# A change to a kernel

A Trainium2 kernel in raw Bass. Each change is traced through the code before it is run; then its result is given, and at the end why.

## The inputs

The reference program's inputs, by name, type and shape:

~~~text
L0_attn_x: float32 [8, 512, 128]
L0_attn_proj_mat: float32 [8, 128]
L0_attn_Wq: float32 [128, 128]
L0_attn_bq: float32 [128]
L0_attn_Wk: float32 [128, 128]
L0_attn_bk: float32 [128]
L0_attn_Wv: float32 [128, 128]
L0_attn_bv: float32 [128]
L0_attn_Wo: float32 [128, 128]
L0_attn_bo: float32 [128]
L0_ffn_W1: float32 [8, 128, 512]
L0_ffn_b1: float32 [8, 512]
L0_ffn_W2: float32 [8, 512, 128]
L0_ffn_b2: float32 [8, 128]
L0_ffn_Wr: float32 [128, 8]
L0_ffn_br: float32 [8]
~~~

## The kernel

This version passes the check below. Parts that the changes do not touch are left out, as marked.

~~~python
import math
from contextlib import ExitStack
import concourse.bass as bass
from concourse import mybir
F32 = mybir.dt.float32
U32 = mybir.dt.uint32
BF16 = mybir.dt.bfloat16
F16 = mybir.dt.float16
ALU = mybir.AluOpType
ACT = mybir.ActivationFunctionType
AX = mybir.AxisListType
P = 128
BATCH, LEN = 8, 512
LT = LEN // P
TILES = BATCH * LT
HEADS, DH = 16, 8
HG = 4
G = HEADS // HG
PADH = P // G
FEAT = 128
SPL = 3
PADW = PADH + DH
STK = SPL * SPL * DH
EXP, HID, HT = 8, 512, 4
UC = 1024
UNITS = 2 * HG * G * LEN // UC
# ... lines 27 to 33 stand in the diff
MAGIC = 12582912.0
# ... lines 35 to 37 left out
MAGIC_LAST = 0.5 - 1.0 / 256
TOPK = 2
ROWS = BATCH * LEN
REGION = ROWS + P
XW = P + 3
N_TILES = 72
UNROLL = 8
RING_X = UNROLL
QUAD = UNROLL // 2
AHEAD = 2
# ... lines 48 to 55 stand in the diff
    return sum((x in POOL_SQ) == pool for x in range(u))
def build(nc, x, proj, Wq, bq, Wk, bk, Wv, bv, Wo, bo, W1, b1, W2, b2, Wr, br,
          c_ident, c_negi, c_mask, c_iota, c_base, c_tile, c_tri, c_tok, c_pad, out):
    parts_dram = nc.dram_tensor("parts_dram", [BATCH, 2, SPL, P, LEN], BF16).ap()
    routed_dram = nc.dram_tensor("routed_dram", [(EXP + 1) * REGION, XW], F32).ap()
# ... lines 61 to 64 left out
    with ctx:
        def sb(name, shape, dt=F32):
            return ctx.enter_context(nc.sbuf_tensor(name, shape, dt))
        def sem(name):
            return ctx.enter_context(nc.semaphore(name))
        ident = sb("ident", [P, P])
# ... lines 71 to 76 left out
        wo_perm = sb("wo_perm", [P, P])
# ... lines 78 to 84 left out
        bo_bc = sb("bo_bc", [P, P])
# ... lines 86 to 92 stand in the diff
        base = sb("base", [P, EXP])
        base_0 = sb("base_0", [P, EXP])
# ... lines 95 to 100 stand in the diff
        xr_T = sb("xr_T", [P, LEN])
# ... lines 102 to 108 left out
        slot_k = sb("slot_k", [P, TOPK, LT, EXP])
# ... lines 110 to 116 stand in the diff
        warm = sb("warm", [P, LT])
        x_all = sb("x_all", [P, TILES, P])
        x_in = sb("x_in", [P, LT, P])
# ... lines 120 to 127 stand in the diff
        kvT = sb("kvT", [P, 2, FEAT])
# ... lines 129 to 134 left out
        mv = sb("mv", [P, LT, 2])
# ... lines 136 to 163 stand in the diff
        rstd_f = take(BATCH * LT).rearrange("p (r t) -> p r t", r=BATCH)
        shift_f = take(BATCH * LT).rearrange("p (r t) -> p r t", r=BATCH)
        ang = ctx.enter_context(nc.psum_tensor("ang", [P, 3, UC], F32))
        misc = ctx.enter_context(nc.psum_tensor("misc", [P, 2, 512], F32))
        banks = [ang[:, i // 2, (i % 2) * 512:(i % 2) * 512 + 512] for i in range(6)] + \
# ... lines 169 to 175 stand in the diff
            "angles", "rounded", "reduced", "sines", "sq_v", "sq_p",
            "xT_mm", "xT_ev", "q_mm", "q_ev", "k_mm", "k_ev", "v_mm", "v_ev", "split", "parts_out",
            "kvT_mm", "kvT_ev", "kv_mm", "kv_ev", "c_mm", "c_ev", "out_mm", "out_ev", "wo_mm",
# ... lines 179 to 192 stand in the diff
        block = ctx.enter_context(nc.Block())
        def wait(eng, name, per, b, off):
            sm = s[name] if isinstance(name, str) else name
            if isinstance(b, int):
                if per * b + off > 0:
                    eng.wait_ge(sm, per * b + off)
            else:
                eng.wait_ge(sm, b * per + off)
        def hold(eng, name, per, b, off):
            wait(eng, name, per, b, off)
            if not isinstance(b, int):
                eng.sem_inc(s["held"], 1)
        def back(i, r, n):
            return (i, r - n) if r >= n else (i - 1, r - n + UNROLL)
        def dense(pads):
            return pads.rearrange("p n (a w) -> p n a w", a=HG)[:, :, :, 0:DH]
        tile8 = [P, LT, EXP]
        def over(v, shape):
            return v.broadcast_to(shape)
# ... lines 212 to 227 left out
            eng.tensor_tensor(f, f, p[:, 0, :], ALU.subtract).then_inc(s["split"], 1)
            hold(eng, "split", 6, b, n + 1)
            eng.tensor_copy(p[:, 1, :], f).then_inc(s["split"], 1)
            wait(eng, "split", 6, b, n + 2)
            eng.tensor_tensor(p[:, 2, :], f, p[:, 1, :], ALU.subtract).then_inc(s["split"], 1)
# ... lines 233 to 238 left out
        def _(sp):
# ... lines 240 to 275 left out
            for dst, src in ((iota[:, :], c_iota.partition_broadcast(P)), (base[:, :], c_base.partition_broadcast(P)),
                             (base_0[:, :], c_base.partition_broadcast(P)), (tile_no[:, :], c_tile.partition_broadcast(P)),
                             (tri[:, :], c_tri), (pad_rows[:, :], c_pad)):
                sp.dma_start(dst, src).then_inc(s["wload"], 16)
# ... lines 280 to 307 stand in the diff
                    hold(sp, "y_at_ok", TOPK, i, r // QUAD + 1 - TOPK)
                    hold(sp, "xb_ok", UNROLL, i, r + 1 - RING_X)
                sp.dma_start(xg[:, r, :], routed_dram[bass.ds(row, P), :]).then_inc(x_in_sem[r], 16)
# ... lines 311 to 316 stand in the diff
            for r in range(UNROLL):
                sp.wait_ge(y_sem[r], 16 * N_TILES // UNROLL)
# ... lines 319 to 327 left out
        def _(pe):
# ... lines 329 to 352 left out
            for i in (1, 2):
                mm = pe.transpose(raw_bank[1][:, (i - 1) * P:i * P], w_raw[:, i, :], ident[:, :])
# ... lines 355 to 357 left out
            pe.wait_ge(s["negi_in"], 16)
# ... lines 359 to 365 stand in the diff
                    pe.wait_ge(s["raw_ev"], 2)
# ... lines 367 to 397 left out
            def reduce_turns(b, ph, u):
                wait(pe, "rounded", UNITS, b, u + 1)
                for t in range(2):
                    mm = pe.matmul(ang[:, slot(ph, u), t * 512:(t + 1) * 512], negi[:, :],
                                   turns[:, u % 2, t * 512:(t + 1) * 512], start=False, stop=True,
                                   skip_group_check=True)
                mm.then_inc(s["reduced"], 1)
# ... lines 405 to 451 left out
            def wo_product(b):
                wait(pe, "out_ev", 1, b, 1)
                for t in range(LT):
                    mm = pe.matmul(misc[:, 1, t * P:(t + 1) * P], outT[:, t * P:(t + 1) * P], woT[:, :],
                                   start=True, stop=True)
                mm.then_inc(s["wo_mm"], 1)
            def rows_T(b, *free):
                wait(pe, "xn_ok", 1, b, 1)
                wait(pe, *free)
                for t in range(LT):
                    mm = pe.transpose(misc[:, 1, t * P:(t + 1) * P], rows_s[:, t, 0:P], ident[:, :])
                mm.then_inc(s["xr_mm"], 1)
            def logits(b, *free):
                wait(pe, "xr_ev", 1, b, 1)
                wait(pe, *free)
                for t in range(LT):
                    mm = pe.matmul(misc[:, 1, t * EXP:(t + 1) * EXP], xr_T[:, t * P:(t + 1) * P], wr_s[:, :],
                                   start=True, stop=True)
                mm.then_inc(s["lg_mm"], 1)
            def ranks(b, *free):
                wait(pe, "picked", 1, b, 1)
                wait(pe, *free)
                o = misc[:, 1, :]
                n = LT * EXP
                pe.matmul(o[:, 0:n], tri[:, :], picks[:, :], start=True, stop=False, skip_group_check=True)
                for t in range(1, LT):
                    pe.matmul(o[:, t * EXP:n], ones_b[:, :], picks[:, 0:n - t * EXP],
                              start=False, stop=False, skip_group_check=True)
                for t in range(LT):
# ... lines 481 to 486 stand in the diff
                for u in range(UNITS):
# ... lines 488 to 493 stand in the diff
                        x_T(b + 1, *(("q_ev", 1, b, 1) if first else ("v_ev", 1, b, 1)))
# ... lines 495 to 498 left out
                    if u == 2 and not first:
                        out_product(b - 1, 3, 0)
# ... lines 501 to 516 stand in the diff
                        kv_turn(b)
# ... lines 518 to 532 left out
            first_heads(2)
# ... lines 534 to 576 stand in the diff
                mm.then_inc(s["h_t"], 1)
            def second_layer(i, r):
                wait(pe, "h_e", UNROLL, i, r + 1)
                wait(pe, "y_e", UNROLL, i, r - 1)
                for j in range(HT):
                    mm = pe.matmul(y_bank[r % 2][:, 0:P], hidT[:, r % 2, j * P:(j + 1) * P],
                                   w_now[:, r % W_RING, AT_W2 + j * P:AT_W2 + (j + 1) * P],
                                   start=(j == 0), stop=(j == HT - 1))
# ... lines 585 to 599 stand in the diff
            def out_evac(b):
                wait(act, "out_mm", HG, b, HG)
                wait(act, "c_ev", 1, b, 1)
                wait(act, "wo_mm", 1, b, 0)
                act.activation(outT[:, :], misc[:, 1, :], ACT.Identity, bias=c_sum[:, :]).then_inc(s["out_ev"], 1)
# ... lines 605 to 612 left out
            def sines(b, ph, u):
# ... lines 614 to 621 left out
                act.activation(f[:, 1, :], a, ACT.Sin, scale=TWO_PI / 2).then_inc(s["sines"], 1)
# ... lines 623 to 628 stand in the diff
                for t in range(LT):
                    ins = act.activation(rows_s[:, t, 0:P], y[:, t, :], ACT.Identity,
                                         bias=shift[:, t:t + 1], scale=rstd[:, t:t + 1])
                ins.then_inc(s["xn_ok"], 1)
            act.dma_start(ident[:, :], c_ident).then_inc(s["k_in"], 16)
            act.dma_start(x_in[:, :, :], x_rows[0]).then_inc(s["xin_in"], 16)
            for dst, src in ((bqk[0:1, :], bk.unsqueeze(0)), (bqk[1:2, :], bq.unsqueeze(0))):
# ... lines 636 to 641 stand in the diff
            proj_evac(0, 0, 1)
            proj_evac(0, 1, 0)
            act.wait_ge(s["sel_mm"], 1)
            for half in range(2):
                at = slice(half * LEN // 2, (half + 1) * LEN // 2)
                act.activation(stk[:, 0, 0, :, at], sel_out[0:STK, :, at], ACT.Copy).then_inc(s["sel_ev"], 1)
            def body(b, ph):
# ... lines 649 to 654 stand in the diff
                        normalize(b - 1)
                    if u in (6, 7) and not last:
                        proj_evac(b + 1, u - 6, 1)
                    if u == 8 and not first:
# ... lines 659 to 681 stand in the diff
                               experts[:, bass.ds(x_e, 1), :].rearrange("p a n -> p (a n)"), ACT.Copy)\
                    .then_inc(s["w_ok"], 1)
            def gates(i, q):
                at = slice(q * QUAD, (q + 1) * QUAD)
                wait(act, "gap_ok", TOPK, i, q + 1)
                wait(act, "y_e", UNROLL, i, (q - 1) * QUAD)
                act.activation(gate[:, at, :], gap[:, at, :], ACT.Sigmoid, scale=2.0).then_inc(s["gate_ok"], 1)
                wait(act, "gate_ok", TOPK, i, q + 1)
            def scale_input(i, r):
                if r % QUAD == 0:
                    gates(i, r // QUAD)
                wait(act, "xb_ok", UNROLL, i, r + 1)
                x_b = xb[:, r % W_RING, :]
# ... lines 695 to 702 stand in the diff
                        scale_input(*back(i, r, 1))
# ... lines 704 to 713 left out
        def _(dve):
            dve.memset(zero_t[:, :], 0.0).then_inc(s["consts"], 1)
            dve.memset(minus_2[:, :], -2.0)
            dve.memset(minus_half[:, :], -0.5)
# ... lines 718 to 723 stand in the diff
            def permuted(w, bank, col):
# ... lines 725 to 739 left out
            dve.tensor_scalar(bqk_t[:, :], raw_bank[0][:, P:P + 2], TURN, None, ALU.mult).then_inc(s["raw_ev"], 1)
# ... lines 741 to 819 left out
                                  over(br_bc[:, :].unsqueeze(1), tile8), ALU.add).then_inc(s["lg_ok"], 1)
# ... lines 821 to 844 left out
            def residual(b):
                wait(dve, "wo_mm", 1, b, 1)
                dve.wait_ge(s["bo_ok"], BATCH)
                dve.wait_ge(s["wload"], 16 * N_WLOADS)
                xb = x_all[:, b * LT:(b + 1) * LT, :] if isinstance(b, int) else x_all[:, bass.ds(b * LT, LT), :]
                dve.tensor_tensor(y[:, :, :], misc[:, 1, :].rearrange("p (t d) -> p t d", t=LT), xb, ALU.add)\
# ... lines 851 to 857 stand in the diff
            def body(b, ph):
                first = isinstance(b, int) and b == 0
                last = isinstance(b, int) and b == BATCH - 1
                for u in range(UNITS):
# ... lines 862 to 867 stand in the diff
                    for step, piece in (() if first else AFTER_ROUND):
# ... lines 869 to 873 left out
                        square(b, u - 2)
# ... lines 875 to 880 stand in the diff
                        late_setup()
# ... lines 882 to 892 left out
            sequences(body)
# ... lines 894 to 936 stand in the diff
                dve.tensor_copy(xgT[:, r % 2, :], xT_bank[r % 2][:, 0:P]).then_inc(s["xT_e"], 1)
            def relu(i, r):
                wait(dve, "h_t", UNROLL, i, r + 1)
# ... lines 940 to 966 left out
            def output(i, r):
                wait(dve, "y_t", UNROLL, i, r + 1)
                wait(dve, "xbg_ok", UNROLL, i, r + 1)
                wait(dve, y_sem[r], 16, i, 0)
# ... lines 971 to 982 stand in the diff
                        if r == AHEAD:
# ... lines 984 to 1003 left out
        def _(pool):
# ... lines 1005 to 1012 left out
            def rsqrt(per, n, base):
                wait(pool, "ln_aggr", per, n, base + 1)
                pool.tensor_tensor(rstd[:, :], mv[:, :, 1], eps_t[:, :], ALU.add).then_inc(s["ln_eps"], 1)
                wait(pool, "ln_eps", per, n, base + 1)
                pool.tensor_tensor(shift[:, :], zero_t[:, :], mv[:, :, 0], ALU.subtract)
                pool.tensor_tensor(rstd[:, :], rstd[:, :], half_t[:, :], ALU.pow).then_inc(s["ln_pow"], 1)
                wait(pool, "ln_pow", per, n, base + 1)
                pool.tensor_tensor(shift[:, :], shift[:, :], rstd[:, :], ALU.mult).then_inc(s["ln_shift"], 1)
# ... lines 1021 to 1055 left out
            def slots_of_picks(b):
                wait(pool, "slot_ok", 1, b, 1)
# ... lines 1058 to 1077 stand in the diff
                wait(pool, "y_e", UNROLL, i, r + 1 - W_RING)
                pool.tensor_tensor(xb[:, r % W_RING, :], xg[:, r % RING_X, 0:P], w_now[:, r % W_RING, AT_B2:AT_B1],
# ... lines 1080 to 1086 stand in the diff
                        hold(pool, "y_e", UNROLL, j, q + 1)
# ... lines 1088 to 1134 left out
~~~

## The check

Each version is built for the chip and then run in the instruction-level simulator with its race detector on. The run must end, and the outputs must be finite and agree with the reference within bounds. A version can fail by a data race, a semaphore race, a deadlock, NaN or inf, wrong values, a read of memory that it has not written, or a refusal by the build. The simulator fills memory that was never written with NaN and refuses most reads of bytes that still belong to an earlier tile.

## Change 1, to the kernel above

~~~diff
--- before.py
+++ after.py
@@ -27,7 +27,7 @@
 HALF = UNITS // 2
 RING = 3
 KV_STEP = [4, 5, 6, 7, 8, 9, 10, 11]
-N_WLOADS = 14
+N_WLOADS = 12
 N_SETUP = 8
 POOL_SQ = (1, 3, 4, 6, 8, 10, 12)
 TURN = 1.0 / (2.0 * math.pi * math.sqrt(DH))
@@ -48,8 +48,11 @@
 SEND_LAG = 3
 AT_W2, AT_B2, AT_B1 = HID, 2 * HID, 2 * HID + P
 WROW = AT_B1 + HT
-EARLY = HG * G * LEN // 2 // WROW
 W_RING = 4
+EARLY_TILES = 40
+EARLY_BATCHES = 6
+BIAS_E = EXP // 2
+ADDS_ON_DVE = 24
 def slot(phase, u):
     return (UNITS * phase + u) % RING
 def before(u, pool):
@@ -86,7 +89,6 @@
         pr = sb("pr", [STK, 3, FEAT])
         prb = sb("prb", [STK, 3, FEAT], BF16)
         proj_stk = sb("proj_stk", [STK, FEAT], BF16)
-        sel = sb("sel", [P, SPL, G, STK], BF16)
         wr_s = sb("wr_s", [P, EXP])
         br_bc = sb("br_bc", [P, EXP])
         iota = sb("iota", [P, EXP])
@@ -95,6 +97,7 @@
         tile_no = sb("tile_no", [P, N_TILES])
         tri = sb("tri", [P, P], F16)
         ones_b = sb("ones_b", [P, P], F16)
+        part_32 = sb("part_32", [P, 1])
         pad_rows = sb("pad_rows", [P, XW])
         rows_s = sb("rows_s", [P, LT, XW])
         ends_u = sb("ends_u", [P, EXP], U32)
@@ -110,7 +113,6 @@
         slots = sb("slots", [P, TOPK, LT], U32)
         b1_raw = sb("b1_raw", [EXP * HT, P])
         b1_s = sb("b1_s", [P, EXP * HT])
-        b2_s = sb("b2_s", [EXP, P])
         eps_t = sb("eps_t", [P, LT])
         half_t = sb("half_t", [P, LT])
         zero_t = sb("zero_t", [P, LT])
@@ -120,8 +122,10 @@
         xT = sb("xT", [P, LEN])
         qk_f = sb("qk_f", [P, 2, LEN])
         parts = sb("parts", [P, 2, SPL, LEN], BF16)
-        weights_mem = sb("weights_mem", [P, EXP * WROW])
-        stk = weights_mem[0:STK, 0:HG * G * LEN].bitcast(BF16).rearrange("p (s a g n) -> p s a g n", s=2, a=HG, g=G)
+        stk = sb("stk", [STK, 2, HG, G, LEN], BF16)
+        experts = sb("experts", [P, EXP, WROW])
+        n_sel = SPL * G * STK
+        sel = experts[:, 0, 0:n_sel // 2].bitcast(BF16).rearrange("p (i g r) -> p i g r", i=SPL, g=G)
         v_pad = sb("v_pad", [P, LT, G, HG * PADW])
         turns = sb("turns", [P, 2, UC], F16)
         feats = sb("feats", [P, HALF, 2, UC])
@@ -136,28 +140,35 @@
         rstd = sb("rstd", [P, LT])
         shift = sb("shift", [P, LT])
         fflat = feats[:, :, :, :].rearrange("p a b c -> p (a b c)")
-        experts = weights_mem[:, :].rearrange("p (e n) -> p e n", e=EXP)
         free_at = [0]
         def take(n):
             free_at[0] += n
             return fflat[:, free_at[0] - n:free_at[0]]
+        fflat_early = HALF // 2 * 2 * UC
         w_now = take(W_RING * WROW).rearrange("p (r n) -> p r n", r=W_RING)
         xg = take(RING_X * XW).rearrange("p (r n) -> p r n", r=RING_X)
         xb = take(W_RING * P).rearrange("p (r n) -> p r n", r=W_RING)
         xgT = take(2 * P).rearrange("p (r n) -> p r n", r=2)
         hidT = take(2 * HID).rearrange("p (r n) -> p r n", r=2)
-        y_row = take(UNROLL * P).rearrange("p (r n) -> p r n", r=UNROLL)
         first_pick = take(UNROLL).rearrange("p (r n) -> p r n", r=UNROLL)
         spare = take(UNROLL).rearrange("p (r n) -> p r n", r=UNROLL)
         gap = take(UNROLL).rearrange("p (r n) -> p r n", r=UNROLL)
         gate = take(UNROLL).rearrange("p (r n) -> p r n", r=UNROLL)
         y_at = take(UNROLL).rearrange("p (r n) -> p r n", r=UNROLL).bitcast(U32)
-        ended = take(N_TILES * EXP).rearrange("p (i e) -> p i e", i=N_TILES)
+        assert free_at[0] <= fflat_early
+        y_row = take(UNROLL * P).rearrange("p (r n) -> p r n", r=UNROLL)
         assert free_at[0] >= BATCH * TOPK * LEN
-        tiles_f = take(4 * EXP).rearrange("p (k e) -> p k e", k=4)
-        tab_f = take(6 * N_TILES).rearrange("p (k i) -> p k i", k=6)
-        tab_row = take(N_TILES).bitcast(U32)
-        tab_e = take(N_TILES).bitcast(U32)
+        tflat = qk_f[:, :, :].rearrange("p s n -> p (s n)")
+        table_at = [0]
+        def cut(n):
+            table_at[0] += n
+            return tflat[:, table_at[0] - n:table_at[0]]
+        ended = cut(EARLY_TILES * EXP).rearrange("p (i e) -> p i e", i=EARLY_TILES)
+        tiles_f = cut(8 * EXP).rearrange("p (k e) -> p k e", k=8)
+        e_f, start_f, row_f = (cut(EARLY_TILES) for _ in range(3))
+        e_w, spare_f = (cut(N_TILES) for _ in range(2))
+        tab_row, tab_e = (cut(N_TILES).bitcast(U32) for _ in range(2))
+        bias_part = (xT[:, :], x_in[:, :, :].rearrange("p t d -> p (t d)"))
         y_back = fflat[:, 0:BATCH * TOPK * LEN].rearrange("p (r k t d) -> p r k t d", r=BATCH, k=TOPK, t=LT)
         stats_f = take(BATCH * LT * 6).rearrange("p (r t n) -> p r t n", r=BATCH, t=LT)
         mv_f = take(BATCH * LT * 2).rearrange("p (r t n) -> p r t n", r=BATCH, t=LT)
@@ -169,7 +180,7 @@
                 [misc[:, i, :] for i in range(2)]
         raw_bank = banks[4:6]
         sel_out = ang[:, 1:3, :].rearrange("p s (g n) -> p (s g) n", n=LEN)
-        xT_bank, h_bank, y_bank = banks[0:2], banks[2:4], banks[6:8]
+        xT_bank, h_bank, y_bank = banks[0:2], banks[2:4], banks[4:6]
         s = {n: sem(n) for n in (
             "k_in", "qv_in", "bias_in", "proj_in", "negi_in", "late_in", "wload", "xload", "xin_in", "v_zero", "consts",
             "raw_T", "raw_ev", "pad_ok", "setup", "sel_0", "sel_ok", "sel_mm", "sel_ev",
@@ -179,14 +190,13 @@
             "y_ok", "bo_ok", "ln_stat", "ln_aggr", "ln_eps", "ln_pow", "ln_shift", "xn_ok", "xr_mm", "xr_ev",
             "lg_mm", "lg_ok", "top_ok", "idx_ok", "no_ok", "off_ok", "hot_ok", "picked", "meta", "rk_mm", "slot_ok", "based",
             "slotk_ok", "slots_ok", "scattered", "pads_at", "pads_in", "rt", "tab_ok",
-            "w1_in", "b1_mm", "b1_ok", "b2_mm", "b2_ok", "gap_ok", "gate_ok", "xbg_ok",
+            "w1_in", "w2_in", "b1_in", "b2_in", "b1_mm", "b1_ok", "bp_mm", "bp_ev", "b2_mm", "b2_ok", "gap_ok", "gate_ok", "xbg_ok",
             "xT_t", "xT_e", "h_t", "h_e", "y_t", "y_e", "w_ok", "xb_ok", "pick1", "pick2", "y_at_ok",
             "sum2", "fin_stat", "fin_aggr", "fin_eps", "fin_rstd", "fin_shift", "stored",
             "fin_ok",
             "held",
         )}
         stk_in = [[sem(f"stk_in{side}{g}") for g in range(HG)] for side in range(2)]
-        w2_in = [sem(f"w2_in{part}") for part in range(2)]
         x_in_sem = [sem(f"x_tile_in{r}") for r in range(RING_X)]
         y_sem = [sem(f"y_sent{r}") for r in range(UNROLL)]
         y_in_sem = [sem(f"y_in{r}") for r in range(BATCH)]
@@ -280,28 +290,29 @@
             own = c_tok.rearrange("(q t) s c -> s q t c", t=LT)
             for q in range(LT):
                 sp.dma_start(rows_s[q * P // LT:(q + 1) * P // LT, :, P:P + 2], own[q]).then_inc(s["wload"], 16)
-            sp.dma_start(b1_raw[:, :], b1.rearrange("e (j p) -> (e j) p", p=P)).then_inc(s["wload"], 16)
-            sp.dma_start(b2_s[:, :], b2).then_inc(s["wload"], 16)
+            def load_second(lo, hi):
+                for x_e in range(lo, hi):
+                    sp.dma_start(experts[:, x_e, AT_W2:AT_B2].rearrange("p (j d) -> p j d", j=HT),
+                                 W2[x_e].rearrange("(j p) d -> p j d", p=P)).then_inc(s["w2_in"], 16)
+            def load_first(lo, hi):
+                sp.dma_start(experts[:, lo:hi, 0:HID], W1[lo:hi].rearrange("e d h -> d e h")).then_inc(s["w1_in"], 16)
             for b in range(1, BATCH - 1):
                 load_x(b + 1)
                 stack(b)
+                if b == 1:
+                    load_second(0, BIAS_E)
+                    sp.dma_start(experts[:, :, AT_B2:AT_B1], b2.unsqueeze(0).broadcast_to([P, EXP, P]))\
+                        .then_inc(s["b2_in"], 16)
+                if b == 2:
+                    load_second(BIAS_E, EXP)
+                if b in (3, 4):
+                    load_first((b - 3) * BIAS_E, (b - 2) * BIAS_E)
             stack(BATCH - 1)
             sp.dma_start(routed_dram[EXP * REGION:EXP * REGION + P, :], pad_rows[:, :]).then_inc(s["pads_in"], 16)
-            for part, (lo, hi) in enumerate(((0, EARLY), (EARLY, EXP))):
-                sp.wait_ge(s["angles"], UNITS * (BATCH - 1) + HALF * (part + 1))
-                for x_e in range(lo, hi):
-                    sp.dma_start(experts[:, x_e, AT_W2:AT_B2].rearrange("p (j d) -> p j d", j=HT),
-                                 W2[x_e].rearrange("(j p) d -> p j d", p=P)).then_inc(w2_in[part], 16)
-                sp.dma_start(experts[:, lo:hi, 0:HID], W1[lo:hi].rearrange("e d h -> d e h")).then_inc(s["w1_in"], 16)
-            sp.wait_ge(s["pads_at"], 1)
-            ends = nc.values_load_multi_w_load_instructions(
-                ends_u[0:1, :], engines=[mybir.EngineType.SP], min_val=0, max_val=EXP * REGION - P)[1]
-            for end in ends:
-                sp.dma_start(routed_dram[bass.ds(end, P), :], pad_rows[:, :]).then_inc(s["pads_in"], 16)
             sp.wait_ge(s["tab_ok"], 2)
             rows = entries(mybir.EngineType.SP, tab_row, 0, (EXP + 1) * REGION - P)
-            sp.wait_ge(s["scattered"], 16 * TOPK * TILES)
-            sp.wait_ge(s["pads_in"], 16 * (EXP + 1))
+            sp.wait_ge(s["scattered"], 16 * TOPK * LT * EARLY_BATCHES)
+            sp.wait_ge(s["out_mm"], HG * (BATCH - 1) + HG // 2)
             def load_tile(i, r, row):
                 if i:
                     hold(sp, "xT_t", UNROLL, i, r + 1 - RING_X)
@@ -311,6 +322,15 @@
             for r in range(UNROLL):
                 load_tile(0, r, rows[r])
             for i in range(1, N_TILES // UNROLL):
+                if i == EARLY_TILES // UNROLL:
+                    sp.wait_ge(s["pads_at"], 1)
+                    ends = nc.values_load_multi_w_load_instructions(
+                        ends_u[0:1, :], engines=[mybir.EngineType.SP], min_val=0, max_val=EXP * REGION - P)[1]
+                    for end in ends:
+                        sp.dma_start(routed_dram[bass.ds(end, P), :], pad_rows[:, :]).then_inc(s["pads_in"], 16)
+                    sp.wait_ge(s["tab_ok"], 4)
+                    sp.wait_ge(s["scattered"], 16 * TOPK * TILES)
+                    sp.wait_ge(s["pads_in"], 16 * (EXP + 1))
                 rows = entries(mybir.EngineType.SP, tab_row, i, (EXP + 1) * REGION - P)
                 for r in range(UNROLL):
                     load_tile(i, r, rows[r])
@@ -359,7 +379,10 @@
             def wo_turn():
                 pe.wait_ge(s["pad_ok"], 2)
                 pe.wait_ge(s["xT_ev"], 2)
-                pe.transpose(misc[:, 0, 0:P], wo_perm[:, :], ident[:, :]).then_inc(s["raw_T"], 1)
+                pe.transpose(misc[:, 0, 0:P], wo_perm[:, :], ident[:, :])
+                pe.wait_ge(s["b1_in"], 16)
+                pe.transpose(misc[:, 0, P:P + EXP * HT], b1_raw[:, :], ident[0:EXP * HT, 0:EXP * HT])\
+                    .then_inc(s["raw_T"], 1)
             def first_heads(i):
                 if i == 0:
                     pe.wait_ge(s["sel_ok"], 1)
@@ -481,6 +504,23 @@
                     mm = pe.matmul(o[:, n:n + EXP], ones_b[:, :], picks[:, t * EXP:(t + 1) * EXP],
                                    start=False, stop=(t == LT - 1), skip_group_check=True)
                 mm.then_inc(s["rk_mm"], 1)
+            def bias_partial(h, *free):
+                pe.wait_ge(s["w2_in"], 16 * EXP)
+                pe.wait_ge(s["b1_ok"], 1)
+                wait(pe, *free)
+                for x_e in range(h * BIAS_E, (h + 1) * BIAS_E):
+                    at = (x_e % BIAS_E) * P
+                    for j in range(HT):
+                        b1_col = b1_s[:, x_e * HT + j:x_e * HT + j + 1]
+                        mm = pe.matmul(misc[32 * j:32 * j + 32, 0, at:at + P], b1_col.broadcast_to([P, 32]),
+                                       experts[:, x_e, AT_W2 + j * P:AT_W2 + (j + 1) * P],
+                                       start=True, stop=True, skip_group_check=True)
+                mm.then_inc(s["bp_mm"], 1)
+            def bias_final(h, *free):
+                pe.wait_ge(s["bp_ev"], h + 1)
+                wait(pe, *free)
+                pe.matmul(misc[:, 1, :], part_32[:, :].broadcast_to([P, P]), bias_part[h], start=True, stop=True)\
+                    .then_inc(s["b2_mm"], 1)
             def body(b, ph):
                 first = isinstance(b, int) and b == 0
                 last = isinstance(b, int) and b == BATCH - 1
@@ -488,6 +528,8 @@
                     angles(b, ph, u)
                     if not (first and u == 0):
                         reduce_turns(b, ph, u - 1)
+                    if last and u in (0, 2):
+                        bias_partial(u // 2, *(("v_ev", 1, b, 1) if u == 0 else ("bp_ev", 1, 0, 1)))
                     if u == 0 and not first:
                         out_product(b - 1, 2, 0)
                     if u == 1 and not last:
@@ -501,16 +543,18 @@
                     if u == 3 and not first:
                         out_product(b - 1, 3, 1)
                     if u in KV_STEP:
-                        kv_product(b, KV_STEP.index(u), *(("raw_ev", 1, b, 3) if first else ("v_ev", 1, b, 1) if last
+                        kv_product(b, KV_STEP.index(u), *(("raw_ev", 1, b, 3) if first else ("bp_ev", 1, 0, 2) if last
                                                              else ("xT_ev", 1, b, 2)))
                     if u == 4 and not first:
                         wo_product(b - 1)
+                    if last and u in (6, 7):
+                        bias_final(u - 6, *(("y_ok", 1, b, 0) if u == 6 else ("b2_ok", 1, 0, 1)))
                     if u == 6 and not last:
                         project(0, 1, b + 1, *(("v_ev", 1, b, 1) if first else ("y_ok", 1, b, 0)))
                     if u == 7 and not last:
                         project(1, 1, b + 1, "k_ev", 1, b, 2)
                     if u == 8 and not first:
-                        rows_T(b - 1, *(("y_ok", 1, b, 0) if last else ("q_ev", 1, b, 2)))
+                        rows_T(b - 1, *(("b2_ok", 1, 0, 2) if last else ("q_ev", 1, b, 2)))
                     if u == 9 and not first:
                         logits(b - 1, "xr_ev", 1, b, 0)
                     if u == 12:
@@ -534,43 +578,18 @@
             pe.wait_ge(s["setup"], N_SETUP)
             sequences(body)
             e = BATCH
-            reduce_turns(e, e % RING, -1)
-            for hg in (2, 3):
-                for a in range(2):
-                    out_product(e - 1, hg, a)
-            wo_product(e - 1)
-            def expert_biases(lo, hi):
-                if lo == 0:
-                    pe.wait_ge(s["sines"], UNITS * BATCH)
-                    pe.transpose(banks[5][:, 0:EXP * HT], b1_raw[:, :], ident[0:EXP * HT, 0:EXP * HT])\
-                        .then_inc(s["b1_mm"], 1)
-                    pe.wait_ge(s["b1_ok"], 1)
-                for x_e in range(lo, hi):
-                    if x_e in (0, EARLY):
-                        part = (0, EARLY).index(x_e)
-                        pe.wait_ge(w2_in[part], 16 * (EARLY, EXP - EARLY)[part])
-                    o = banks[3 + x_e // 4][:, (x_e % 4) * P:(x_e % 4 + 1) * P]
-                    pe.matmul(o, ident[0:EXP, x_e:x_e + 1].broadcast_to([EXP, P]), b2_s[:, :],
-                              start=True, stop=False)
-                    for j in range(HT):
-                        mm = pe.matmul(o, b1_s[:, x_e * HT + j:x_e * HT + j + 1].broadcast_to([P, P]),
-                                       experts[:, x_e, AT_W2 + j * P:AT_W2 + (j + 1) * P],
-                                       start=False, stop=(j == HT - 1))
-                mm.then_inc(s["b2_mm"], 1)
-            expert_biases(0, EXP // 2)
-            rows_T(e - 1, "y_ok", 1, e, 0)
-            logits(e - 1, "xr_ev", 1, e, 0)
-            ranks(e - 1, "lg_ok", 1, e, 0)
-            expert_biases(EXP // 2, EXP)
-            pe.wait_ge(s["based"], BATCH)
             def x_turn(i, r):
                 wait(pe, x_in_sem[r % RING_X], 16, i, 16 * (r // RING_X) + 16)
                 wait(pe, "xT_e", UNROLL, i, r - 1)
+                if i == 0 and r < 2:
+                    pe.wait_ge(s["sines"], UNITS * BATCH - 1)
                 pe.transpose(xT_bank[r % 2][:, 0:P], xg[:, r % RING_X, 0:P], ident[:, :]).then_inc(s["xT_t"], 1)
             def first_layer(i, r):
                 wait(pe, "xT_e", UNROLL, i, r + 1)
                 wait(pe, "w_ok", UNROLL, i, r + 1)
                 wait(pe, "h_e", UNROLL, i, r - 1)
+                if i == 0 and r < 2:
+                    pe.wait_ge(s["sines"], UNITS * BATCH)
                 for j in range(HT):
                     mm = pe.matmul(h_bank[r % 2][:, j * P:(j + 1) * P], w_now[:, r % W_RING, j * P:(j + 1) * P],
                                    xgT[:, r % 2, :], start=True, stop=True)
@@ -585,15 +604,29 @@
                 mm.then_inc(s["y_t"], 1)
             def steps(i, head, tail):
                 for r in range(UNROLL):
+                    n = UNROLL * i + r
                     if not tail:
                         first_layer(i, r)
+                    if n == 0:
+                        wo_product(e - 1)
+                    if n == 6:
+                        rows_T(e - 1, "y_ok", 1, e, 0)
+                    if n == 8:
+                        logits(e - 1, "xr_ev", 1, e, 0)
+                    if n == 14:
+                        ranks(e - 1, "lg_ok", 1, e, 0)
                     if not (head and r < 1) and not (tail and r > 0):
                         second_layer(*back(i, r, 1))
                     if not tail and not (r >= UNROLL - 2 and isinstance(i, int)
                                          and i == N_TILES // UNROLL - 1):
                         x_turn(i, r + 2)
+            reduce_turns(e, e % RING, -1)
+            out_product(e - 1, 2, 0)
+            out_product(e - 1, 2, 1)
             x_turn(0, 0)
             x_turn(0, 1)
+            out_product(e - 1, 3, 0)
+            out_product(e - 1, 3, 1)
             tile_steps(steps)
         @block.scalar
         def _(act):
@@ -623,6 +656,10 @@
             def rows_evac(b):
                 wait(act, "xr_mm", 1, b, 1)
                 act.activation(xr_T[:, :], misc[:, 1, :], ACT.Copy).then_inc(s["xr_ev"], 1)
+            def bias_evac(h):
+                act.wait_ge(s["bp_mm"], h + 1)
+                act.wait_ge(s["v_mm"], BATCH)
+                act.activation(bias_part[h], misc[:, 0, :], ACT.Copy).then_inc(s["bp_ev"], 1)
             def normalize(b):
                 wait(act, "ln_shift", 1, b, 1)
                 wait(act, "scattered", 16 * TOPK * LT, b, 0)
@@ -636,6 +673,7 @@
                 act.dma_start(dst, src).then_inc(s["bias_in"], 16)
             act.dma_start(mask[:, :], c_mask).then_inc(s["proj_in"], 16)
             act.dma_start(negi[:, :], c_negi).then_inc(s["negi_in"], 16)
+            act.dma_start(b1_raw[:, :], b1.rearrange("e (j p) -> (e j) p", p=P)).then_inc(s["b1_in"], 16)
             act.wait_ge(s["consts"], 1)
             act.activation(warm[:, :], zero_t[:, :], ACT.Sin)
             act.wait_ge(s["raw_ev"], 1)
@@ -649,6 +687,8 @@
                 first = isinstance(b, int) and b == 0
                 last = isinstance(b, int) and b == BATCH - 1
                 for u in range(UNITS):
+                    if last and u in (1, 3):
+                        bias_evac(u // 2)
                     if u == 3 and not first:
                         out_evac(b - 1)
                     if u == 7 and not first:
@@ -659,23 +699,11 @@
                         rows_evac(b - 1)
                     sines(b, ph, u)
             sequences(body)
-            out_evac(BATCH - 1)
-            act.wait_ge(s["b1_mm"], 1)
-            b1_T = banks[5][:, 0:EXP * HT]
-            act.activation(experts[:, :, AT_B1:WROW], b1_T.rearrange("p (e j) -> p e j", e=EXP), ACT.Copy,
-                           scale=-1.0)
-            act.activation(b1_s[:, :], b1_T, ACT.Copy).then_inc(s["b1_ok"], 1)
-            normalize(BATCH - 1)
-            rows_evac(BATCH - 1)
             act.activation(warm[:, :], zero_t[:, :], ACT.Sigmoid)
-            for h in range(2):
-                act.wait_ge(s["b2_mm"], h + 1)
-                act.activation(experts[:, h * EXP // 2:(h + 1) * EXP // 2, AT_B2:AT_B1],
-                               banks[3 + h].rearrange("p (e d) -> p e d", e=EXP // 2), ACT.Copy)\
-                    .then_inc(s["b2_ok"], 1)
             act.wait_ge(s["w1_in"], 32)
             act.wait_ge(s["b2_ok"], 2)
             act.wait_ge(s["tab_ok"], 2)
+            act.wait_ge(s["out_mm"], HG * (BATCH - 1) + HG // 2)
             def weights(i, r, x_e):
                 wait(act, "y_e", UNROLL, i, r + 1 - W_RING)
                 act.activation(w_now[:, r % W_RING, :],
@@ -695,8 +723,17 @@
                 act.activation(x_b, x_b, ACT.Copy, scale=gate[:, r, :]).then_inc(s["xbg_ok"], 1)
             def steps(i, head, tail):
                 if not tail:
+                    if i == EARLY_TILES // UNROLL:
+                        act.wait_ge(s["tab_ok"], 4)
                     x_e = entries(mybir.EngineType.Activation, tab_e, i, EXP - 1)
                 for r in range(UNROLL):
+                    n = UNROLL * i + r
+                    if n == 1:
+                        out_evac(BATCH - 1)
+                    if n == 4:
+                        normalize(BATCH - 1)
+                    if n == 7:
+                        rows_evac(BATCH - 1)
                     if not tail:
                         weights(i, r, x_e[r])
                     if not (head and r < 1) and not (tail and r > 0):
@@ -718,6 +755,7 @@
             dve.memset(eps_t[:, :], EPS)
             dve.memset(ones_b[:, :], 1.0)
             dve.memset(half_t[:, :], -0.5)
+            dve.memset(part_32[:, :], 1.0 / 32)
             def x_evac(b):
                 wait(dve, "xT_mm", 1, b, 1)
                 dve.tensor_copy(xT[:, :], misc[:, 0, :]).then_inc(s["xT_ev"], 1)
@@ -851,7 +889,91 @@
                     .then_inc(s["y_ok"], 1)
             def wo_evac():
                 dve.wait_ge(s["raw_T"], 3)
+                b1_T = misc[:, 0, P:P + EXP * HT]
+                dve.tensor_copy(b1_s[:, :], b1_T)
+                dve.tensor_scalar(experts[:, :, AT_B1:WROW], b1_T.rearrange("p (e j) -> p e j", e=EXP), -1.0, None,
+                                  ALU.mult).then_inc(s["b1_ok"], 1)
                 dve.tensor_copy(woT[:, :], misc[:, 0, 0:P]).then_inc(s["raw_ev"], 1)
+            def bias_add(h):
+                dve.wait_ge(s["b2_mm"], h + 1)
+                dve.wait_ge(s["b2_in"], 16)
+                b2_h = experts[:, h * BIAS_E:(h + 1) * BIAS_E, AT_B2:AT_B1]
+                dve.tensor_tensor(b2_h, misc[:, 1, :].rearrange("p (e d) -> p e d", e=BIAS_E), b2_h, ALU.add)\
+                    .then_inc(s["b2_ok"], 1)
+            n_rt = [0]
+            def rchain(ins):
+                n_rt[0] += 1
+                ins.then_inc(s["rt"], 1)
+                dve.wait_ge(s["rt"], n_rt[0])
+            cnt, full, cum_a, cum_b, used, whole, gain, first_at = (tiles_f[:, k, :] for k in range(8))
+            late_n = N_TILES - EARLY_TILES
+            def counted(bias):
+                rchain(dve.tensor_tensor(cnt, base[:, :], base_0[:, :], ALU.subtract))
+                rchain(dve.tensor_scalar(cnt, cnt, 1.0 / P, bias, ALU.mult, ALU.add))
+                rchain(dve.tensor_scalar(whole, cnt, MAGIC, -MAGIC, ALU.add, ALU.add))
+            def summed(src, a, b):
+                for dst, prev, d in ((a, src, 1), (b, a, 2), (a, b, 4)):
+                    dve.tensor_copy(dst[:, 0:d], prev[:, 0:d])
+                    rchain(dve.tensor_tensor(dst[:, d:EXP], prev[:, d:EXP], prev[:, 0:EXP - d], ALU.add))
+            def ended_by(n, ends):
+                cube = [P, n, EXP]
+                rchain(dve.tensor_tensor(ended[:, 0:n, :], over(tile_no[:, 0:n].unsqueeze(2), cube),
+                                         over(ends.unsqueeze(1), cube), ALU.is_ge))
+            def begun(n, steps):
+                cube = [P, n, EXP]
+                rchain(dve.tensor_reduce(e_f[:, 0:n], ended[:, 0:n, :], AX.X, ALU.add))
+                rchain(dve.tensor_tensor(ended[:, 0:n, :], ended[:, 0:n, :], over(steps.unsqueeze(1), cube), ALU.mult))
+                rchain(dve.tensor_reduce(start_f[:, 0:n], ended[:, 0:n, :], AX.X, ALU.add))
+            def early_counts(b):
+                dve.wait_ge(s["split"], 6 * BATCH)
+                wait(dve, "based", 1, b, 0)
+                counted(-MAGIC_LAST)
+                dve.tensor_copy(full, whole)
+                summed(whole, cum_a, cum_b)
+            def early_ends(b):
+                ended_by(EARLY_TILES, cum_a)
+                rchain(dve.tensor_tensor(used, full, cum_a, ALU.subtract))
+                rchain(dve.tensor_scalar(used, used, float(EARLY_TILES), 0.0, ALU.add, ALU.max))
+                rchain(dve.tensor_tensor(used, used, full, ALU.min))
+            def early_starts(b):
+                begun(EARLY_TILES, full)
+                rchain(dve.tensor_scalar(spare_f, tile_no[:, :], float(P), None, ALU.mult))
+            def early_table(b):
+                n = EARLY_TILES
+                rchain(dve.tensor_tensor(start_f, tile_no[:, 0:n], start_f, ALU.subtract))
+                rchain(dve.tensor_scalar(start_f, start_f, float(P), None, ALU.mult))
+                rchain(dve.scalar_tensor_tensor(out=row_f, in0=e_f, scalar=float(REGION), in1=start_f,
+                                                op0=ALU.mult, op1=ALU.add))
+                dve.tensor_copy(e_w[:, 0:n], e_f)
+                dve.tensor_copy(tab_row[:, 0:n], row_f).then_inc(s["tab_ok"], 1)
+                dve.tensor_copy(tab_e[:, 0:n], e_f).then_inc(s["tab_ok"], 1)
+            def late_counts():
+                dve.wait_ge(s["based"], BATCH)
+                dve.tensor_copy(ends_u[:, :], base[:, :]).then_inc(s["pads_at"], 1)
+                counted(MAGIC_LAST)
+                rchain(dve.tensor_tensor(full, whole, used, ALU.subtract))
+                dve.tensor_copy(gain, whole)
+                rchain(dve.tensor_tensor(gain[:, 0:EXP - 1], whole[:, 0:EXP - 1], used[:, 1:EXP], ALU.subtract))
+                summed(full, cum_a, cum_b)
+            def late_ends():
+                ended_by(late_n, cum_a)
+                rchain(dve.tensor_scalar(first_at, used, float(P), None, ALU.mult))
+            def late_starts():
+                begun(late_n, gain)
+            def late_table():
+                n = late_n
+                e_l, s_l, r_l, in_use = e_f[:, 0:n], start_f[:, 0:n], row_f[:, 0:n], ended[:, 0:n, 0]
+                rchain(dve.tensor_tensor(s_l, tile_no[:, 0:n], s_l, ALU.subtract))
+                rchain(dve.tensor_scalar(s_l, s_l, float(P), first_at[:, 0:1], ALU.mult, ALU.add))
+                rchain(dve.tensor_scalar(in_use, e_l, float(EXP), None, ALU.is_lt))
+                rchain(dve.tensor_tensor(s_l, s_l, in_use, ALU.mult))
+                rchain(dve.scalar_tensor_tensor(out=r_l, in0=e_l, scalar=float(REGION), in1=s_l,
+                                                op0=ALU.mult, op1=ALU.add))
+                rchain(dve.tensor_scalar(e_w[:, EARLY_TILES:N_TILES], e_l, float(EXP - 1), None, ALU.min))
+                dve.tensor_copy(tab_row[:, EARLY_TILES:N_TILES], r_l).then_inc(s["tab_ok"], 1)
+                dve.tensor_copy(tab_e[:, EARLY_TILES:N_TILES], e_w[:, EARLY_TILES:N_TILES]).then_inc(s["tab_ok"], 1)
+            EARLY_TABLE = ((0, early_counts), (1, early_ends), (2, early_starts), (3, early_table))
+            LAST_ROUND = ((7, bias_add), (8, bias_add))
             BEFORE_ROUND = ((6, moments), (10, take_logits), (13, move_base))
             AFTER_ROUND = ((5, residual), (10, largest))
             AFTER_SQUARE = ((5, statistics), (10, which), (12, take_ranks), (13, slot_numbers))
@@ -862,6 +984,9 @@
                     for step, piece in (() if first else BEFORE_ROUND):
                         if u == step:
                             piece(b - 1)
+                    for step, piece in (LAST_ROUND if last else ()):
+                        if u == step:
+                            piece(u - LAST_ROUND[0][0])
                     round_turns(b, ph, u)
                     if u == 11:
                         kvT_evac(b)
@@ -875,6 +1000,9 @@
                     for step, piece in (() if first else AFTER_SQUARE):
                         if u == step:
                             piece(b - 1)
+                    for step, piece in (EARLY_TABLE if last else ()):
+                        if u == step:
+                            piece(b)
                     if u == 1 and not last:
                         x_evac(b + 1)
                     if first and u == 1:
@@ -894,43 +1022,9 @@
             e = BATCH
             square(e, -2)
             square(e, -1)
-            for piece in (residual, statistics, moments, take_logits, largest, which, take_ranks, move_base,
-                          slot_numbers):
-                piece(e - 1)
-            n_rt = [0]
-            def rchain(ins):
-                n_rt[0] += 1
-                ins.then_inc(s["rt"], 1)
-                dve.wait_ge(s["rt"], n_rt[0])
-            dve.wait_ge(s["based"], BATCH)
-            dve.wait_ge(s["out_ev"], BATCH)
-            cnt, full, cum_a, cum_b = (tiles_f[:, k, :] for k in range(4))
-            dve.tensor_copy(ends_u[:, :], base[:, :]).then_inc(s["pads_at"], 1)
-            rchain(dve.tensor_tensor(cnt, base[:, :], base_0[:, :], ALU.subtract))
-            rchain(dve.tensor_scalar(cnt, cnt, 1.0 / P, MAGIC_LAST, ALU.mult, ALU.add))
-            rchain(dve.tensor_scalar(full, cnt, MAGIC, -MAGIC, ALU.add, ALU.add))
-            src, dst = full, cum_a
-            for d in (1, 2, 4):
-                dve.tensor_copy(dst[:, 0:d], src[:, 0:d])
-                rchain(dve.tensor_tensor(dst[:, d:EXP], src[:, d:EXP], src[:, 0:EXP - d], ALU.add))
-                src, dst = dst, (cum_b if dst is cum_a else cum_a)
-            cube = [P, N_TILES, EXP]
-            rchain(dve.tensor_tensor(ended, over(tile_no[:, :].unsqueeze(2), cube), over(src.unsqueeze(1), cube),
-                                     ALU.is_ge))
-            e_f, start_f, in_use, e_w, row_f, spare_f = (tab_f[:, k, :] for k in range(6))
-            rchain(dve.tensor_scalar(spare_f, tile_no[:, :], float(P), None, ALU.mult))
-            rchain(dve.tensor_reduce(e_f, ended, AX.X, ALU.add))
-            rchain(dve.tensor_tensor(ended, ended, over(full.unsqueeze(1), cube), ALU.mult))
-            rchain(dve.tensor_reduce(start_f, ended, AX.X, ALU.add))
-            rchain(dve.tensor_tensor(start_f, tile_no[:, :], start_f, ALU.subtract))
-            rchain(dve.tensor_scalar(in_use, e_f, float(EXP), float(P), ALU.is_lt, ALU.mult))
-            rchain(dve.tensor_tensor(start_f, start_f, in_use, ALU.mult))
-            rchain(dve.scalar_tensor_tensor(out=row_f, in0=e_f, scalar=float(REGION), in1=start_f,
-                                            op0=ALU.mult, op1=ALU.add))
-            rchain(dve.tensor_scalar(e_w, e_f, float(EXP - 1), None, ALU.min))
-            dve.tensor_copy(tab_row, row_f).then_inc(s["tab_ok"], 1)
-            dve.tensor_copy(tab_e, e_w).then_inc(s["tab_ok"], 1)
-            dve.wait_ge(s["tab_ok"], 2)
+            LAST_PIECES = ((0, residual), (1, statistics), (2, moments), (9, take_logits), (10, largest), (11, which),
+                           (15, take_ranks), (16, move_base), (17, slot_numbers))
+            LATE_TABLE = ((18, late_counts), (20, late_ends), (22, late_starts), (24, late_table))
             def x_evac_tile(i, r):
                 wait(dve, "xT_t", UNROLL, i, r + 1)
                 wait(dve, "h_t", UNROLL, i, r - 1)
@@ -971,12 +1065,27 @@
                 dve.scalar_tensor_tensor(out=y_row[:, r, :], in0=y_bank[r % 2][:, 0:P], scalar=gate[:, r, :],
                                          in1=xb[:, r % W_RING, :], op0=ALU.mult, op1=ALU.add)\
                     .then_inc(s["y_e"], 1)
+            def add_input(i, r):
+                wait(dve, x_in_sem[r % RING_X], 16, i, 16)
+                wait(dve, "w_ok", UNROLL, i, r + 1)
+                wait(dve, "y_e", UNROLL, i, r + 1 - W_RING)
+                dve.tensor_tensor(xb[:, r % W_RING, :], xg[:, r % RING_X, 0:P], w_now[:, r % W_RING, AT_B2:AT_B1],
+                                  ALU.add).then_inc(s["xb_ok"], 1)
             def steps(i, head, tail):
                 for r in range(UNROLL):
+                    n = UNROLL * i + r
+                    if n < ADDS_ON_DVE:
+                        add_input(i, r)
                     if not tail:
                         relu(i, r)
                     if not (head and r < 1) and not (tail and r > 0):
                         output(*back(i, r, 1))
+                    for step, piece in LAST_PIECES:
+                        if n == step:
+                            piece(e - 1)
+                    for step, piece in LATE_TABLE:
+                        if n == step:
+                            piece()
                     if not tail:
                         if not (r >= UNROLL - 2 and isinstance(i, int) and i == N_TILES // UNROLL - 1):
                             x_evac_tile(*((i, r + 2) if r < UNROLL - 2 else (i + 1, r + 2 - UNROLL)))
@@ -1058,20 +1167,15 @@
                 for k in range(TOPK):
                     ins = pool.tensor_tensor(slot_k[:, k, :, :], hot[:, k, :, :], slot_m[:, :, :], ALU.mult)
                 ins.then_inc(s["slotk_ok"], 1)
-            def send_rows(b, k):
+            def send_rows(b, k, tiles=range(LT)):
                 hold(pool, "slots_ok", 1, b, 1)
                 hold(pool, "meta", 1, b, 1)
-                for t in range(LT):
+                for t in tiles:
                     pool.indirect_dma_start(routed_dram, bass.IndirectOffsetOnAxis(slots[:, k, t:t + 1], 0),
                                             rows_s[:, t, :], None).then_inc(s["scattered"], 16)
             sequences(body)
             square(BATCH, -2)
             square(BATCH, -1)
-            rsqrt(1, BATCH - 1, 0)
-            chosen(BATCH - 1)
-            slots_of_picks(BATCH - 1)
-            for k in range(TOPK):
-                send_rows(BATCH - 1, k)
             def add_input(i, r):
                 wait(pool, x_in_sem[r % RING_X], 16, i, 16)
                 wait(pool, "w_ok", UNROLL, i, r + 1)
@@ -1080,7 +1184,16 @@
                                    ALU.add).then_inc(s["xb_ok"], 1)
             def steps(i, head, tail):
                 for r in range(UNROLL):
-                    if not tail:
+                    n = UNROLL * i + r
+                    if n == 3:
+                        rsqrt(1, BATCH - 1, 0)
+                    if n == 13:
+                        chosen(BATCH - 1)
+                    if n == 17:
+                        slots_of_picks(BATCH - 1)
+                    if 19 <= n < 19 + TOPK * LT:
+                        send_rows(BATCH - 1, (n - 19) // LT, ((n - 19) % LT,))
+                    if not tail and n >= ADDS_ON_DVE:
                         add_input(i, r)
                     if not (head and r < SEND_LAG) and not (tail and r >= SEND_LAG):
                         j, q = back(i, r, SEND_LAG)
~~~

### Trace

1. Hunks, in order.
 - `N_WLOADS` goes from 14 to 12. `EARLY` is dropped; `EARLY_TILES` 40, `EARLY_BATCHES` 6, `BIAS_E` 4 and `ADDS_ON_DVE` 24 arrive.
 - `stk` becomes its own tensor, `sel` becomes a view of `experts[:, 0, ...]`, `part_32` is new, and `b2_s` goes.
 - `take` is reordered; the table moves to `qk_f` through `cut`; `bias_part` is laid on `xT` and `x_in`.
 - `y_bank` moves from banks 6-7 to banks 4-5. New semaphores are `w2_in`, `b1_in`, `b2_in`, `bp_mm` and `bp_ev`.
 - SP loads weights during batches 1-4 and starts tiles after six scattered batches; pads and the late table come at i = 5.
 - PE gets the b1 transpose in `wo_turn`, plus `bias_partial` and `bias_final`; its last-batch `wo_product`, `rows_T`, `logits` and `ranks` move into `steps`.
 - ACT gets `bias_evac`; its last-batch evacuations move into `steps`.
 - DVE gets `bias_add`, `EARLY_TABLE`, `LAST_PIECES`, `LATE_TABLE` and `add_input`.
 - Pool's final pieces move into `steps`.

2. Sizes. HG = 4, G = 16 // 4 = 4, UNITS = 2·4·4·512/1024 = 16, HALF = 8, STK = 72, WROW = 1156.
 The first `take` run is 4·1156 + 8·131 + 512 + 256 + 1024 + 5·8 = 4624 + 1048 + 512 + 256 + 1024 + 40 = 7504 floats. `fflat_early` is 4·2·1024 = 8192, so the first assert holds. With `y_row` the total is 8528, at least 8192, so the second holds.
 `cut` takes 320 + 64 + 120 + 144 + 144 = 792 of `qk_f`'s 1024 floats. `sel` needs 3·4·72/2 = 432 floats, below 512.
 Separating `stk` adds 32 KiB per partition. Too many declarations are left out to form the SBUF total, so space stays a small open risk.

3. Do the `wload` counts still match? Two SP loads (`b1_raw`, `b2_s`) leave `wload`, and 14 - 2 = 12. `b1_raw` now increments `b1_in` from ACT, and `wo_turn` waits for 16 before its transpose. The count is consistent.

4. Is `sel` overwritten while live? It occupies columns 0 to 431 of expert 0, part of W1. `load_second` writes from column 512, the b2 load from 1024, and `wo_evac` from `AT_B1` = 1152. Only `load_first(0, 4)`, issued at b = 3 after `stack(3)`, touches it. `sel` feeds the stacking matmul counted by `sel_mm`, during setup. The waits inside `stack` are left out, so the printed lines show no fault here but not the full edge.

5. Is `bias_partial` legal? Its output is `misc[32*j:32*j+32, 0, at:at+P]`, with M = 32 at start partitions 0, 32, 64 and 96. The Trainium skill's TensorE page takes the column tile from the output's start partition at those values. Each matmul has `start=True` and stands alone, so nothing accumulates. `part_32` = 1/32 over 128 partitions sums the four j parts, each repeated 32 times, so the arithmetic is right.

6. Can the bias chain stall? At u = 0 of batch 7, PE waits `v_ev` ≥ 8, `b1_ok` ≥ 1 and `w2_in` ≥ 128. SP issues eight W2 loads at 16 each, which makes 128. ACT at u = 1 waits `bp_mm` ≥ 1 and `v_mm` ≥ 8 before it overwrites `xT`. PE at u = 2 waits `bp_ev` ≥ 1.
 `bias_final(0)` at u = 6 waits `y_ok` ≥ 7, and DVE runs `residual(6)` at u = 5. `bias_add(0)` at u = 7 waits `b2_mm` ≥ 1; PE's u = 7 waits `b2_ok` ≥ 1. Every producer lies earlier in its own engine's order, so this chain closes.

7. What does `early_counts` wait for? The calling lines are `for step, piece in (EARLY_TABLE if last else ()): if u == step: piece(b)` with `(0, early_counts)`. So DVE calls `early_counts(7)` at u = 0 of the last body. Inside stand `dve.wait_ge(s["split"], 6 * BATCH)` and `wait(dve, "based", 1, b, 0)`. The helper computes `per * b + off` = 1·7 + 0 = 7, so DVE waits for `based` ≥ 7.

8. How many `based` increments can exist by then? `BEFORE_ROUND` holds `(13, move_base)`, called as `piece(b - 1)` and skipped when `first`. Body 1 at u = 13 runs `move_base(0)`, body 4 runs `move_base(3)`, and body 6 runs `move_base(5)`. At u = 0 of body 7, batches 0 to 5 have been moved: six. `move_base(6)` sits at u = 13 of body 7, on the same DVE stream, behind the wait.

9. Could `based` run ahead of one per batch? Its increment line is left out. The old code waited `dve.wait_ge(s["based"], BATCH)` after `move_base(7)` and then read `base`; PE waited for the same value before reusing bank 7, `misc[:, 1, :]`. Those waits at 8 guard the eighth batch only if each batch adds one and setup adds none.
 If the increment sat in `take_ranks` instead, that piece is at u = 12, also after u = 0. Even a Pool increment would depend on batch 6's ranks, whose `picked`, `rk_mm` and DVE pieces `largest`, `which` and `take_ranks` for batch 6 come at u = 10 to 12 of body 7.

10. Does another line confirm the intended count? SP's `16 * TOPK * LT * EARLY_BATCHES` covers six batches, 0 to 5, which is the state of `base` at u = 0. The wait asks for a seventh. The neighbouring convention agrees: `("y_ok", 1, b, 0)` means batch b - 1 is finished.
 So DVE stops at u = 0 of batch 7 and never reaches `round_turns` for u = 1. PE then blocks in `reduce_turns` on `rounded`. ACT blocks on `reduced`, and SP at the latest on `tab_ok` ≥ 2. Nothing can raise `based`.

11. Remaining places, briefly. `y_bank` on banks 4-5 is first written after the last sines through `first_layer`'s wait `sines` ≥ 128. For n < 24, `add_input` is on DVE and afterwards on Pool, both counting `xb_ok`. The late table starts at n = 24, and SP asks `tab_ok` ≥ 4 at i = 5. All of these lie beyond the stall and cannot be met first.

12. Weighing. The wait of step 7 cannot be met on any schedule, since its only possible source is later in the waiting engine's own order. An SBUF refusal (step 2) or an unseen gap in `stack` (step 4) would come earlier, but no printed line shows either. The forecast is a deadlock at the start of the last batch.

Verdict before the run: it deadlocks (chance of passing: 6 in 100).

### Result

The version deadlocked.

~~~text
DeadlockException: Deadlock detected!
simulate(): machine quiescent with 31 timeline(s) still parked — deadlock:
  core 0 I-10577: parked on SemWait { wait: SyncWait { sync_type: semaphore, id: 122, ant_name: Some("sines"), wait_mode: sem_ge_imm, wait_value: Some(114), wait_reg: None }, receive_overhead_ns: 35 }
  core 0 I-407: parked on SemWait { wait: SyncWait { sync_type: semaphore, id: 172, ant_name: Some("tab_ok"), wait_mode: sem_ge_imm, wait_value: Some(2), wait_reg: None }, receive_overhead_ns: 0 }
  core 0 I-4159: parked on SemWait { wait: SyncWait { sync_type: semaphore, id: 120, ant_name: Some("rounded"), wait_mode: sem_ge_imm, wait_value: Some(114), wait_reg: None }, receive_overhead_ns: 29 }
[cut]
~~~

## Trying a fix

Steps 7 to 10 found it. Here `rounded` ≥ 114 is 16·7 + 2, the wait of `reduce_turns` for u = 1, and `tab_ok` ≥ 2 matches the table waits. The cut print omits `based`. Only `early_counts` asks one batch too many; `based` ≥ 6 is enough.

~~~diff
--- before.py
+++ after.py
@@ -927,5 +927,5 @@
             def early_counts(b):
                 dve.wait_ge(s["split"], 6 * BATCH)
-                wait(dve, "based", 1, b, 0)
+                wait(dve, "based", 1, b, -1)
                 counted(-MAGIC_LAST)
                 dve.tensor_copy(full, whole)
~~~

At b = 7 the wait becomes `based` ≥ 6, supplied by `move_base(5)` in body 6, so `base` holds exactly the six batches of `EARLY_BATCHES`. `move_base(6)` follows at u = 13 and cannot disturb the count. No memory is added. The risk is a second fault in the tile phase or the late table, which this stall hid; the printed waits there appear to close. Chance of passing: 82 in 100.

The patched version failed with a data race.

~~~text
RaceCondition: Single-core race (core 0)
WRITE(qk_f) without proper synchronization with prior op WRITE(qk_f) which is DVE instruction #592, but this WRITE is only synchronized with DVE instructions through #591.
Prior Instruction I-9187 : DVE TensorCopy wait:S[rt]>=21 out=[dt.float32@qk_f_set+368:[[1024, 128], [1, 8]]] in=[dt.float32@qk_f_set+360:[[1024, 128], [1, 8]]] 
Current Instruction I-9188 : DVE TensorTensor out=[dt.float32@qk_f_set+368:[[1024, 128], [1, 7]]] in=[dt.float32@qk_f_set+360:[[1024, 128], [1, 7]], dt.float32@qk_f_set+353:[[1024, 128], [1, 7]]] op=AluOpType.subtract  update:S[rt]++1
~~~

### A second try, on top of the first

The first fault is gone: `rt` ≥ 21 is counted inside `late_counts`, so DVE passed the early table, whose chain adds 17, then `counted` 3 and `full` 1. The new race was hidden. `tiles_f` begins at column 320, so 368 is `gain`, 360 `whole` and 353 `used[:, 1:EXP]`. `dve.tensor_copy(gain, whole)` writes eight columns and the next subtract rewrites seven of them with no wait between. Only column 7 needs the copy; narrowing it makes the writes disjoint, as in `summed`. A like missing order lies where `xb_ok` changes hands at n = 24: Pool's add waits for `y_e` ≥ 21 and `w_ok` ≥ 25, which order DVE's increments only through 23. Its increment could stand in for DVE's 24th, so Pool must first wait for 24.

~~~diff
--- before.py
+++ after.py
@@ -953,5 +953,5 @@
                 counted(MAGIC_LAST)
                 rchain(dve.tensor_tensor(full, whole, used, ALU.subtract))
-                dve.tensor_copy(gain, whole)
+                dve.tensor_copy(gain[:, EXP - 1:EXP], whole[:, EXP - 1:EXP])
                 rchain(dve.tensor_tensor(gain[:, 0:EXP - 1], whole[:, 0:EXP - 1], used[:, 1:EXP], ALU.subtract))
                 summed(full, cum_a, cum_b)
@@ -1194,4 +1194,6 @@
                     if 19 <= n < 19 + TOPK * LT:
                         send_rows(BATCH - 1, (n - 19) // LT, ((n - 19) % LT,))
+                    if n == ADDS_ON_DVE:
+                        pool.wait_ge(s["xb_ok"], ADDS_ON_DVE)
                     if not tail and n >= ADDS_ON_DVE:
                         add_input(i, r)
~~~

The copy writes column 7 and the subtract columns 0 to 6, so no write overlaps and `gain` keeps its values; later `rt` waits cover both before `begun` reads them. Pool's new wait closes, since DVE's first 24 adds need nothing Pool does from n = 24 on. No memory or increment is added. A further hidden race in the late table or tile hand-offs remains the main risk, though the printed chains there look ordered. Chance of passing: 77 in 100.

The patched version passed the check.

The pass confirms the wait at six and the narrowed `gain` copy, which cures the write race: column 7 alone is copied and the values stay the same. Pool's wait on `xb_ok` answers a gap that no run reported, and no run tested it alone, so its need is not proven. The patched version was not run on a chip.

## Why change 1 failed

The code decides it: a wait needs an increment that does not come later in the waiting engine's own stream. Before the change the table's wait at `BATCH` stood after `move_base` for the last batch, and no `gain` copy existed.

The second fault has its own rule: the race detector asks that two DVE writes to the same bytes have a wait that covers the first, or an explicit drain, between them; disjoint ranges need none. `rchain` waits only after its own instruction, so a plain `tensor_copy` in front of it is not yet waited for. `summed` is safe because its copy and its add write different columns.

A chip would hang too (not run): the code's wait is unsatisfiable, which the Trainium skill's hang page names as a cause.

The trace in hindsight. The forecast was right. Steps 7 and 8 decided it.

One detail of step 11 is wrong: `LATE_TABLE` starts at n = 18 with `late_counts`, and only its last piece, `late_table`, stands at n = 24. The forecast does not rest on it. The trace also passed over the overlapping writes to `gain` in `late_counts`, which the stall hid and the first try's run reported.

Step 9 rested on left-out lines for where `based` is incremented; the wait at six and the pass of the patched version support its count. The part of step 10 that puts ACT on `reduced` is not confirmed by the lines shown. The space doubt in step 2 is settled, since the version was built and simulated. The `stack` doubt in step 4 was reported in no run, and the patched version passed the race detector.

To carry over. When a piece of work is inserted into a software-pipelined loop with a wait on a per-batch semaphore, count how many increments can come before that exact trip: those earlier on the waiting engine's own stream and those of other engines that do not need it to go on, including the lag of `piece(b - 1)` against `piece(b)`. Then read on past the stall: an unwaited copy whose bytes the next instruction rewrites is a race of its own.
